# Folding the first layer's residual identity into the dequantised weight tiles, with reordered input splits and a reworked tile-release protocol

A Trainium2 kernel in raw Bass, reviewed for correctness before it was run.

## The reference

~~~python
import numpy as np
import jax
import jax.numpy as jnp
def _softmax(x, axis=-1):
    return jax.nn.softmax(x, axis=axis)
def _gelu(x):
    return jax.nn.gelu(x, approximate=True)
def _silu(x):
    return jax.nn.silu(x)
def _sigmoid(x):
    return jax.nn.sigmoid(x)
def _layernorm(x, axis=-1, eps=1e-05):
    m = jnp.mean(x, axis=axis, keepdims=True)
    v = jnp.var(x, axis=axis, keepdims=True)
    return (x - m) / jnp.sqrt(v + eps)
def _scatter_add(tgt, idx, src, axis=0):
    return tgt.at[idx].add(src)
def _segment_sum(src, seg, n):
    return jax.ops.segment_sum(src, seg, n)
kernel_name = 'mk_cond_resid_d2_seqx_r4_c8823d'
def setup_inputs(seed: int=0):
    np.random.seed(seed)
    _w = jnp.asarray
    def _rec_inputs():
        import jax
        import jax.numpy as jnp
        _rk = jax.random.key(seed)
        x = -0.000125 + 0.9999 * jax.random.normal(jax.random.fold_in(_rk, 1), (8, 256, 1024), jnp.float32)
        _lenS = 256 - jax.random.randint(jax.random.fold_in(_rk, 7), (8,), 0, max(1, 256 // 4) + 1, jnp.int32)
        _lenS2 = 256 - jax.random.randint(jax.random.fold_in(_rk, 8), (8,), 0, max(1, 256 // 4) + 1, jnp.int32)
        condB_codebook = -0.0625 + 0.715345 * jax.random.normal(jax.random.fold_in(_rk, 11), (8,), jnp.float32)
        itok_B_0_15 = jax.random.randint(jax.random.fold_in(_rk, 12), (8,), 0, 16, jnp.int32)
        return (x, condB_codebook, itok_B_0_15)
    x, condB_codebook, itok_B_0_15 = _rec_inputs()
    def _L0_cond_setup():
        import jax, jax.numpy as jnp
        import numpy as np
        GROUP = 128
        LORA_ALPHA = 32.0
        LORA_RANK = 64
        key = jax.random.key(seed)
        k1, k2, k3, k4 = jax.random.split(key, 4)
        O, I = (1024, 1024)
        x = jax.random.normal(k1, (4, 512, I), dtype=jnp.float32)
        weight = jax.random.normal(k2, (O, I), dtype=jnp.float32) * 0.02
        wg = weight.reshape(O, I // GROUP, GROUP)
        scale_log = jnp.log(jnp.clip(jnp.max(jnp.abs(wg), axis=2, keepdims=True), 1e-05))
        codebook = jnp.array([-1.0, -0.25, 0.0, 1.0], dtype=jnp.float32)
        lora_A = jax.random.normal(k3, (LORA_RANK, I), dtype=jnp.float32) * 0.02
        lora_B = jax.random.normal(k4, (O, LORA_RANK), dtype=jnp.float32) * 0.02
        return {'x': x, 'weight': weight, 'scale_log': scale_log, 'codebook': codebook, 'lora_A': lora_A, 'lora_B': lora_B}
    _L0_cond_all = _L0_cond_setup()
    _L0_cond_in = {k: v for k, v in _L0_cond_all.items() if k in ('weight', 'scale_log', 'lora_A', 'lora_B')}
    del _L0_cond_all
    def _L1_cond_setup():
        import jax, jax.numpy as jnp
        import numpy as np
        SCALING = 16.0 / 16
        key = jax.random.key(seed)
        k1, k2, k3, k4, k5 = jax.random.split(key, 5)
        B, S, D_IN, D_OUT, R, N_ADPT = (8, 512, 1024, 1024, 16, 16)
        x = jax.random.normal(k1, (B, S, D_IN), dtype=jnp.float32)
        adapter_indices = jax.random.randint(k2, (B,), 0, N_ADPT, dtype=jnp.int32)
        W = jax.random.normal(k3, (D_IN, D_OUT), dtype=jnp.float32) * 0.02
        lora_A = jax.random.normal(k4, (N_ADPT, D_IN, R), dtype=jnp.float32) * 0.02
        lora_B = jax.random.normal(k5, (N_ADPT, R, D_OUT), dtype=jnp.float32) * 0.02
        return {'x': x, 'adapter_indices': adapter_indices, 'W': W, 'lora_A': lora_A, 'lora_B': lora_B}
    _L1_cond_all = _L1_cond_setup()
    _L1_cond_in = {k: v for k, v in _L1_cond_all.items() if k in ('W', 'lora_A', 'lora_B')}
    del _L1_cond_all
    return {'x': x, 'condB_codebook': condB_codebook, 'itok_B_0_15': itok_B_0_15, 'L0_cond_weight': _L0_cond_in['weight'], 'L0_cond_scale_log': _L0_cond_in['scale_log'], 'L0_cond_lora_A': _L0_cond_in['lora_A'], 'L0_cond_lora_B': _L0_cond_in['lora_B'], 'L1_cond_W': _L1_cond_in['W'], 'L1_cond_lora_A': _L1_cond_in['lora_A'], 'L1_cond_lora_B': _L1_cond_in['lora_B']}
def reference(x, condB_codebook, itok_B_0_15, L0_cond_weight, L0_cond_scale_log, L0_cond_lora_A, L0_cond_lora_B, L1_cond_W, L1_cond_lora_A, L1_cond_lora_B):
    import jax
    import jax.numpy as jnp
    def _L0_cond_ref(x, weight, scale_log, codebook, lora_A, lora_B):
        import jax, jax.numpy as jnp
        import numpy as np
        GROUP = 128
        LORA_ALPHA = 32.0
        LORA_RANK = 64
        O, I = weight.shape
        lora_delta = lora_B @ lora_A * (LORA_ALPHA / LORA_RANK)
        cb = codebook / jnp.clip(jnp.max(jnp.abs(codebook)), 1e-08)
        scale = jnp.exp(scale_log)
        wg = (weight + lora_delta).reshape(O, I // GROUP, GROUP)
        normalized = wg / scale
        thresholds = (cb[:-1] + cb[1:]) * 0.5
        idx = jnp.searchsorted(thresholds, normalized, side='left')
        quantized = cb[idx]
        w = jax.lax.stop_gradient(quantized - normalized) + normalized
        w_q = (w * scale).reshape(O, I)
        w_eff = w_q + lora_delta
        return x @ w_eff.T
    def _L1_cond_ref(x, adapter_indices, W, lora_A, lora_B):
        import jax, jax.numpy as jnp
        import numpy as np
        SCALING = 16.0 / 16
        base_out = jnp.einsum('bsi,io->bso', x, W)
        A = lora_A[adapter_indices]
        Bm = lora_B[adapter_indices]
        xr = jnp.einsum('bsi,bir->bsr', x, A)
        lora_out = jnp.einsum('bsr,bro->bso', xr, Bm)
        return base_out + lora_out * SCALING
    x = x + _L0_cond_ref(x, L0_cond_weight, L0_cond_scale_log, condB_codebook, L0_cond_lora_A, L0_cond_lora_B)
    x = x + _L1_cond_ref(x, itok_B_0_15, L1_cond_W, L1_cond_lora_A, L1_cond_lora_B)
    return x
_drawn_inputs = setup_inputs
def setup_inputs(seed=0):
    import zlib
    import numpy as np
    out = dict(_drawn_inputs(seed))
    spreads = {}
    factors = {}
    for name, (base, spread) in spreads.items():
        noise = np.random.default_rng([zlib.crc32(name.encode()), seed]).standard_normal(out[name].shape)
        drawn = base * np.exp(spread * noise) if base else spread * noise
        out[name] = jnp.asarray(drawn.astype(out[name].dtype))
    for name, factor in factors.items():
        out[name] = (out[name] * factor).astype(out[name].dtype)
    return out
~~~

## The kernel before

This version passed the check below.

~~~python
import concourse.bass as bass
from concourse import mybir
from contextlib import ExitStack
P = 128
def two_layers(nc, xT, codebook, adapter, weightT, scale_log, lora0_a, lora0_bT, w1, lora1_a, lora1_b, out):
    f32, f32r, i32, u8 = mybir.dt.float32, mybir.dt.float32r, mybir.dt.int32, mybir.dt.uint8
    ALU, ACT, AX = mybir.AluOpType, mybir.ActivationFunctionType, mybir.AxisListType
    NB = xT.shape[0]
    D = w1.shape[0]
    DT = D // P
    TOK = xT.shape[2] // DT
    TT = TOK // P
    NA, R1, _ = lora1_b.shape
    R0 = lora0_bT.shape[0] // 2
    G = scale_log.shape[1] // DT
    HB = D // 2
    QI = 2
    QC = QI * P
    OP = 2
    NQ = DT // QI
    NJ = DT // OP
    STEPS = NQ * NJ
    SE = OP * QC
    NL = codebook.shape[1]
    assert 2 * R0 == P and NB * R1 == P and 8 * R1 == P and OP * QC == 512 and NL == 8 and G == DT
    ctx = ExitStack()
    def sem(name):
        return ctx.enter_context(nc.semaphore(name))
    def sb(stack, name, shape, dt):
        return stack.enter_context(nc.sbuf_tensor(name, shape, dt))
    with ctx:
        ids = sb(ctx, "ids", [1, NB], i32)
        NS = DT + 3
        early = ExitStack()
        stage = sb(early, "stage", [P, NS, D], f32)
        early.close()
        m_hi = sb(ctx, "m_hi", [P, DT, D], f32r)
        m_lo = sb(ctx, "m_lo", [P, DT, D], f32r)
        u_hi = sb(ctx, "u_hi", [P, DT, NB * R1], f32r)
        u_lo = sb(ctx, "u_lo", [P, DT, NB * R1], f32r)
        one = ExitStack()
        a0_hi = sb(one, "a0_hi", [P, D], f32r)
        a0_lo = sb(one, "a0_lo", [P, D], f32r)
        b0_hl = sb(one, "b0_hl", [P, D], f32r)
        delta = sb(one, "delta", [P, 4, SE], f32)
        wraw = sb(one, "wraw", [P, 2, OP, QC], f32)
        norm = sb(one, "norm", [P, 3, SE], f32)
        quan = sb(one, "quan", [P, 3, SE], f32)
        upper = sb(one, "upper", [P, SE], f32)
        mask = sb(one, "mask", [P, 2, NL - 1, SE], u8)
        a1_hi = sb(one, "a1_hi", [P, DT, NB * R1], f32r)
        a1_lo = sb(one, "a1_lo", [P, DT, NB * R1], f32r)
        ident = sb(one, "ident", [P, P], f32)
        ident_r = sb(one, "ident_r", [P, P], f32r)
        cbn = sb(one, "cbn", [P, NL], f32)
        cbt = sb(one, "cbt", [P, NL], f32)
        cbmax = sb(one, "cbmax", [P, 2], f32)
        thr = sb(one, "thr", [P, NL - 1], f32)
        brk = sb(one, "brk", [P, NL - 1], f32)
        negbrk = sb(one, "negbrk", [P, NL - 1], f32)
        scale = sb(one, "scale", [P, DT * G], f32)
        rscale = sb(one, "rscale", [P, DT * G], f32)
        ex = sb(one, "ex", [P, 3, DT * G], f32)
        ki = sb(one, "ki", [P, 2, DT * G], i32)
        kb = sb(one, "kb", [P, 2, DT * G], i32)
        weff_hi = sb(one, "weff_hi", [P, 3, OP, QC], f32r)
        weff_lo = sb(one, "weff_lo", [P, 3, OP, QC], f32r)
        ut = sb(one, "ut", [P, QC], f32)
        w_hi = sb(one, "w_hi", [P, DT, D], f32r)
        w_lo = sb(one, "w_lo", [P, DT, D], f32r)
        one.close()
        x_raw = sb(ctx, "x_raw", [P, 2, DT * TOK], f32)
        b_raw = sb(ctx, "b_raw", [P, D], f32)
        x_hi = sb(ctx, "x_hi", [P, 2, DT, TOK], f32r)
        x_lo = sb(ctx, "x_lo", [P, 2, DT, TOK], f32r)
        b_hl = sb(ctx, "b_hl", [P, 2, D], f32r)
        u_st = sb(ctx, "u_st", [P, 2, DT, 4, 2, R1], f32r)
        p_hl = sb(ctx, "p_hl", [P, 2, TOK], f32r)
        y = sb(ctx, "y", [P, 2, D], f32)
        acc = [ctx.enter_context(nc.psum_tensor(f"acc{i}", [P, HB], f32)) for i in range(4)]
        ps_u = ctx.enter_context(nc.psum_tensor("ps_u", [P, HB], f32))
        ps_t = ctx.enter_context(nc.psum_tensor("ps_t", [P, HB], f32))
        ps_d = [ctx.enter_context(nc.psum_tensor(f"ps_d{i}", [P, OP, QC], f32)) for i in range(2)]
        codebook_in = sem("codebook_in")
        scale_log_in = sem("scale_log_in")
        ids_in = sem("ids_in")
        staged_in = [sem(f"staged_in{i}") for i in range(NS)]
        rest_in = [sem(f"rest_in{i}") for i in range(2)]
        weight_in = [sem(f"weight_in{i}") for i in range(2)]
        x_in = [sem(f"x_in{i}") for i in range(2)]
        b_in = sem("b_in")
        y_out = [sem(f"y_out{i}") for i in range(2)]
        ident_made = sem("ident_made")
        brk_ready = sem("brk_ready")
        scale_ready = sem("scale_ready")
        diag_added = sem("diag_added")
        hi_made = sem("hi_made")
        lo_made_v = sem("lo_made_v")
        lo_made_g = sem("lo_made_g")
        vchain = sem("vchain")
        last_chain = sem("last_chain")
        gchain = sem("gchain")
        delta_mm = sem("delta_mm")
        delta_sb = sem("delta_sb")
        wsum = sem("wsum")
        norm_ready = sem("norm_ready")
        mask_ready = sem("mask_ready")
        upper_started = sem("upper_started")
        select_done = sem("select_done")
        weff_ready = sem("weff_ready")
        weff_ready_v = sem("weff_ready_v")
        weff_hi_ready = sem("weff_hi_ready")
        weff_lo_ready = sem("weff_lo_ready")
        weff_lo_ready_v = sem("weff_lo_ready_v")
        weff_used = sem("weff_used")
        m_acc = sem("m_acc")
        m_hi_ready = sem("m_hi_ready")
        m_lo_ready = sem("m_lo_ready")
        ut_mm = sem("ut_mm")
        ut_sb = sem("ut_sb")
        u_back = sem("u_back")
        u_hi_ready = sem("u_hi_ready")
        u_lo_ready = sem("u_lo_ready")
        x_hi_ready = sem("x_hi_ready")
        x_lo_ready = sem("x_lo_ready")
        b_hi_ready = sem("b_hi_ready")
        b_lo_ready = sem("b_lo_ready")
        u_st_ready = sem("u_st_ready")
        p_mm = sem("p_mm")
        p_hi_ready = sem("p_hi_ready")
        p_lo_ready = sem("p_lo_ready")
        y_mm = sem("y_mm")
        y_act = sem("y_act")
        y_dve = sem("y_dve")
        block = ctx.enter_context(nc.Block())
        B0, A0, A1 = [("b0", 0), ("b0", 1)], [("a0", 0), ("a0", 1)], ("a1", 0)
        W = [("w", t) for t in range(DT)]
        SLOT = {"b0": 0, "a0": 1, "a1": 2, "w": 3}
        SPLITS = [B0[0], A0[0], B0[1], W[0], A0[1], W[1], W[2], W[3], A1] + W[4:]
        BY_POOL = [B0[0], A0[0], B0[1], W[0], W[3], W[5]]
        BY_VECTOR = [A0[1], W[1], W[2], A1, W[4], W[6], W[7]]
        MASK_ORDER = [0, 4, 1, 5, 2, 6, 3]
        LAST = STEPS - 1
        def slot(piece):
            return SLOT[piece[0]] + (piece[1] if piece[0] == "w" else 0)
        def columns(piece):
            return (slice(0, QC), slice(QC, D))[piece[1]] if piece[0] in ("a0", "b0") else slice(0, D)
        def staged(piece, rows=slice(0, P)):
            s = stage[rows, slot(piece), columns(piece)]
            return s.rearrange("p (b t r) -> p t b r", b=NB, t=DT) if piece == A1 else s
        def split_to(piece, t, rows=slice(0, P)):
            if piece == A1:
                return t[:].rearrange("p t (b r) -> p t b r", b=NB)
            return t[rows, piece[1], :] if piece[0] == "w" else t[rows, columns(piece)]
        HIGH_OF = {"b0": b0_hl, "a0": a0_hi, "a1": a1_hi, "w": w_hi}
        LOW_OF = {"b0": b0_hl, "a0": a0_lo, "a1": a1_lo, "w": w_lo}
        def stage_wait(eng, piece):
            loads = NB if piece == A1 else 1
            done = staged_in[slot(piece)] if piece[1] == 0 or piece[0] == "w" else rest_in[slot(piece)]
            eng.wait_ge(done, 16 * loads)
        def high_wait(eng, piece):
            eng.wait_ge(hi_made, SPLITS.index(piece) + 1)
        def low_wait(eng, piece):
            if piece in BY_POOL:
                eng.wait_ge(lo_made_g, BY_POOL.index(piece) + 1)
            else:
                eng.wait_ge(lo_made_v, BY_VECTOR.index(piece) + 1)
        def scales(t, k):
            q, j = k // NJ, k % NJ
            t = t[:].rearrange("p (t g) -> p t g", g=G)[:, j * OP:(j + 1) * OP, q * QI:(q + 1) * QI]
            return t.unsqueeze(3).broadcast_to([P, OP, QI, P])
        def weff_wait(eng, k):
            eng.wait_ge(weff_ready, min(k + 1, LAST))
            if k == LAST:
                eng.wait_ge(weff_ready_v, 1)
        def weff_lo_wait(eng, k):
            eng.wait_ge(weff_lo_ready, min(k + 1, LAST))
            if k == LAST:
                eng.wait_ge(weff_lo_ready_v, 1)
        def y_bank(b, tt, h):
            if b == 0 and tt == 0:
                return ps_d[h][:].rearrange("p t c -> p (t c)")
            return acc[2 * tt + h][:]
        @block.sync
        def _(sp):
            def load_factor(name, src, n):
                done = (staged_in, rest_in)[n][SLOT[name]]
                c = columns((name, n))
                sp.dma_start(stage[:, SLOT[name], c], src[:, c]).then_inc(done, 16)
            def load_w(t):
                sp.dma_start(stage[:, slot(W[t]), :], w1[t * P:(t + 1) * P, :]).then_inc(staged_in[slot(W[t])], 16)
            def load_a1(b):
                e = sp.value_load(ids[0:1, b:b + 1], min_val=0, max_val=NA - 1)
                sp.dma_start(stage[:, slot(A1), b * DT * R1:(b + 1) * DT * R1],
                             lora1_a[bass.ds(e, 1), :, :].rearrange("a p c -> (a p) c")
                             ).then_inc(staged_in[slot(A1)], 16)
            def load_weight(k):
                q, j = k // NJ, k % NJ
                if k >= 2:
                    sp.wait_ge(wsum, k - 1)
                sp.dma_start(wraw[:, k % 2, :, :], weightT[j, :, :, q * QC:(q + 1) * QC]
                             ).then_inc(weight_in[k % 2], 16)
            load_factor("b0", lora0_bT, 0)
            load_factor("a0", lora0_a, 0)
            sp.dma_start(ex[:, 0, :], scale_log).then_inc(scale_log_in, 16)
            sp.dma_start(cbt[:], codebook).then_inc(codebook_in, 16)
            load_factor("b0", lora0_bT, 1)
            load_weight(0)
            load_w(0)
            load_weight(1)
            load_factor("a0", lora0_a, 1)
            sp.dma_start(ids[:], adapter).then_inc(ids_in, 16)
            for t in range(1, 4):
                load_w(t)
            sp.wait_ge(ids_in, 16)
            for b in range(NB):
                load_a1(b)
                if b % 2:
                    load_w(4 + b // 2)
                if b == 1:
                    load_weight(2)
            for k in range(3, STEPS):
                load_weight(k)
            def load_x(b, slot):
                sp.dma_start(x_raw[:, slot, :], xT[bass.ds(b, 1), :, :].rearrange(
                    "b p c -> (b p) c")).then_inc(x_in[slot], 16)
            def load_b(b):
                e = sp.value_load(ids[0:1, b:b + 1], min_val=0, max_val=NA - 1)
                src = lora1_b[bass.ds(e, 1), :, :].rearrange("a r n -> (a r) n")
                for g in range(P // R1):
                    sp.dma_start(b_raw[g * R1:(g + 1) * R1, :], src).then_inc(b_in, 16)
            def store(b, tt, done):
                sp.wait_ge(y_act, done)
                sp.wait_ge(y_dve, done)
                sp.dma_start(out[bass.ds(b * TT + tt, 1), :, :].rearrange("t p n -> (t p) n"),
                             y[:, tt, :]).then_inc(y_out[tt], 16)
            sp.wait_ge(delta_mm, STEPS)
            load_x(0, 0)
            weff_wait(sp, LAST)
            load_x(1, 1)
            load_b(0)
            for b in range(NB):
                if b + 1 < NB:
                    sp.wait_ge(b_hi_ready, b + 1)
                    sp.wait_ge(b_lo_ready, b + 1)
                    load_b(b + 1)
                if b + 2 < NB:
                    sp.wait_ge(x_hi_ready, b + 1)
                    sp.wait_ge(x_lo_ready, b + 1)
                    load_x(b + 2, b % 2)
                for tt in range(TT):
                    store(b, tt, b * TT + tt + 1)
            for tt in range(TT):
                sp.wait_ge(y_out[tt], 16 * NB)
        @block.gpsimd
        def _(pool):
            g = nc.gpsimd
            chain = [0]
            def link(ins):
                chain[0] += 1
                ins.then_inc(gchain, 1)
                pool.wait_ge(gchain, chain[0])
            link(g.memset(ident[:], 0.0))
            g.affine_select(out=ident[:], in_=ident[:], compare_op=ALU.not_equal, fill=1.0, base=0,
                            pattern=[[-1, P]], channel_multiplier=1).then_inc(ident_made, 1)
            pool.wait_ge(ident_made, 1)
            def diag(t):
                stage_wait(pool, W[t])
                d = stage[:, slot(W[t]), t * P:(t + 1) * P]
                g.tensor_tensor(d, d, ident[:], ALU.add).then_inc(diag_added, 1)
            def low(piece, rows=slice(0, P)):
                high_wait(pool, piece)
                g.tensor_tensor(split_to(piece, LOW_OF[piece[0]], rows), staged(piece, rows),
                                split_to(piece, HIGH_OF[piece[0]], rows).bitcast(f32),
                                ALU.subtract).then_inc(lo_made_g, 1)
            low(B0[0], slice(R0, P))
            low_wait(pool, B0[0])
            low(A0[0])
            low_wait(pool, A0[0])
            low(B0[1], slice(R0, P))
            low_wait(pool, B0[1])
            diag(0)
            low(W[0])
            for t in range(1, 4):
                diag(t)
            def low_weff(k):
                pool.wait_ge(weff_hi_ready, k + 1)
                if k >= 3:
                    pool.wait_ge(weff_used, k - 2)
                g.tensor_tensor(weff_lo[:, k % 3, :, :].rearrange("p t c -> p (t c)"), quan[:, k % 3, :],
                                weff_hi[:, k % 3, :, :].rearrange("p t c -> p (t c)").bitcast(f32),
                                ALU.subtract).then_inc(weff_lo_ready, 1)
            def dequantise(k):
                v = quan[:, k % 3, :]
                pool.wait_ge(select_done, 8 * (k + 1))
                link(g.tensor_tensor(v, v, norm[:, k % 3, :], ALU.subtract))
                link(g.tensor_tensor(v, v, norm[:, k % 3, :], ALU.add))
                v4 = v.rearrange("p (t g c) -> p t g c", t=OP, g=QI)
                link(g.tensor_tensor(v4, v4, scales(scale, k), ALU.mult))
                pool.wait_ge(delta_sb, k + 1)
                g.tensor_tensor(v, v, delta[:, k % 4, :], ALU.add).then_inc(weff_ready, 1)
            pool.wait_ge(scale_ready, 1)
            for k in range(LAST):
                if k:
                    low_weff(k - 1)
                dequantise(k)
                if k in (0, 1):
                    diag(2 * k + 4)
                    diag(2 * k + 5)
                if k in (1, 2):
                    low(W[2 * k + 1])
            low_weff(LAST - 1)
        @block.scalar
        def _(act):
            a = nc.scalar
            def high(piece):
                stage_wait(act, piece)
                if piece[0] == "w":
                    act.wait_ge(diag_added, piece[1] + 1)
                a.activation(split_to(piece, HIGH_OF[piece[0]]), staged(piece), ACT.Copy).then_inc(hi_made, 1)
            def copy_delta(k):
                act.wait_ge(delta_mm, k + 1)
                if k >= 4:
                    act.wait_ge(weff_ready, k - 3)
                a.activation(delta[:, k % 4, :], ps_d[k % 2][:].rearrange("p t c -> p (t c)"), ACT.Copy,
                             scale=0.5).then_inc(delta_sb, 1)
            def masks(k, order):
                act.wait_ge(norm_ready, k + 1)
                if k >= 2:
                    act.wait_ge(select_done, 8 * (k - 1))
                for i in order:
                    a.activation(mask[:, k % 2, i, :], norm[:, k % 3, :], ACT.Sign,
                                 bias=negbrk[:, i:i + 1]).then_inc(mask_ready, 1)
            def start_upper(k):
                if k:
                    act.wait_ge(select_done, 8 * k)
                a.activation(upper[:], cbn[:, 4:5].broadcast_to([P, SE]), ACT.Copy).then_inc(upper_started, 1)
            def high_weff(k):
                weff_wait(act, k)
                if k >= 3:
                    act.wait_ge(weff_used, k - 2)
                    act.wait_ge(weff_lo_ready, k - 2)
                a.activation(weff_hi[:, k % 3, :, :].rearrange("p t c -> p (t c)"), quan[:, k % 3, :],
                             ACT.Copy).then_inc(weff_hi_ready, 1)
            def high_m(q, bank):
                act.wait_ge(m_acc, 4 * q + bank + 1)
                a.activation(m_hi[:, q * QI + bank // 2, bank % 2 * HB:(bank % 2 + 1) * HB], acc[bank][:],
                             ACT.Copy).then_inc(m_hi_ready, 1)
            def take_ut(q):
                act.wait_ge(ut_mm, q + 1)
                if q:
                    act.wait_ge(u_back, q)
                a.activation(ut[:], ps_u[:, 0:QC], ACT.Copy).then_inc(ut_sb, 1)
            def high_u(q):
                act.wait_ge(u_back, q + 1)
                a.activation(u_hi[:, q * QI:(q + 1) * QI, :],
                             ps_t[:, 0:QC].rearrange("p (t c) -> p t c", t=QI), ACT.Copy).then_inc(u_hi_ready, 1)
            high(B0[0])
            high(A0[0])
            act.wait_ge(ident_made, 1)
            a.activation(ident_r[:], ident[:], ACT.Copy).then_inc(ident_made, 1)
            high(B0[1])
            copy_delta(0)
            high(W[0])
            copy_delta(1)
            act.wait_ge(brk_ready, 1)
            for k in range(STEPS + 1):
                if 2 <= k + 2 < STEPS:
                    if k:
                        copy_delta(k + 2)
                ended = k - NJ - 2 if k < STEPS and k >= NJ + 2 else -1
                q = ended // NJ if ended >= 0 and ended % NJ == 0 else None
                if k < STEPS:
                    masks(k, MASK_ORDER[:1])
                    start_upper(k)
                    masks(k, MASK_ORDER[1:3])
                    if q is not None:
                        high_m(q, 2)
                    masks(k, MASK_ORDER[3:5])
                    if k == 1:
                        high_weff(0)
                    masks(k, MASK_ORDER[5:6])
                    if q is not None:
                        high_m(q, 3)
                    masks(k, MASK_ORDER[6:])
                if q is not None:
                    take_ut(q)
                if k == 0:
                    copy_delta(2)
                    high(A0[1])
                    high(W[1])
                before = k + 1 - NJ - 2
                q = before // NJ if 0 <= before and before % NJ == 0 and k + 1 < STEPS else None
                if q is not None:
                    high_m(q, 0)
                if k >= 2:
                    high_weff(k - 1)
                if q is not None:
                    high_m(q, 1)
                if k >= NJ and k % NJ == 0 and k // NJ >= 2:
                    high_u(k // NJ - 2)
                if 1 <= k < NJ:
                    high(W[2 * k])
                    high(W[2 * k + 1])
                if k == 1:
                    high(A1)
            def high_x(b):
                act.wait_ge(x_in[b % 2], 16 * (b // 2 + 1))
                if b >= 2:
                    act.wait_ge(y_mm, 2 * TT * (b - 1))
                if b == 1:
                    weff_lo_wait(act, LAST)
                a.activation(x_hi[:, b % 2, :, :].rearrange("p t c -> p (t c)"), x_raw[:, b % 2, :],
                             ACT.Copy).then_inc(x_hi_ready, 1)
            def high_b(b):
                act.wait_ge(b_in, 16 * (P // R1) * (b + 1))
                if b >= 2:
                    act.wait_ge(y_mm, 2 * TT * (b - 1))
                a.activation(b_hl[:, b % 2, :], b_raw[:], ACT.Copy).then_inc(b_hi_ready, 1)
            def stack_u(b):
                if b >= 2:
                    act.wait_ge(p_mm, b - 1)
                for c, u in enumerate((u_hi, u_lo)):
                    src = u[:, :, b * R1:(b + 1) * R1].bitcast(f32).unsqueeze(2).broadcast_to([P, DT, 4, R1])
                    a.activation(u_st[:, b % 2, :, :, c, :], src, ACT.Copy).then_inc(u_st_ready, 1)
            high_x(0)
            take_ut(NQ - 1)
            for bank in range(4):
                high_m(NQ - 1, bank)
            high_u(NQ - 1)
            act.wait_ge(u_hi_ready, NQ)
            act.wait_ge(u_lo_ready, NQ)
            stack_u(0)
            high_b(0)
            for b in range(NB):
                if b + 1 < NB:
                    high_x(b + 1)
                    stack_u(b + 1)
                act.wait_ge(p_mm, b + 1)
                if b >= 2:
                    act.wait_ge(y_mm, 2 * TT * (b - 1))
                a.activation(p_hl[:, b % 2, :], ps_u[:, 0:TOK], ACT.Copy).then_inc(p_hi_ready, 1)
                if b + 1 < NB:
                    high_b(b + 1)
                for tt in range(TT):
                    act.wait_ge(y_mm, 2 * (b * TT + tt) + 1)
                    if b:
                        act.wait_ge(y_out[tt], 16 * b)
                    a.activation(y[:, tt, 0:HB], y_bank(b, tt, 0), ACT.Copy).then_inc(y_act, 1)
        @block.vector
        def _(dve):
            v = nc.vector
            chain = [0]
            def low(piece):
                high_wait(dve, piece)
                v.tensor_tensor(split_to(piece, LOW_OF[piece[0]]), staged(piece),
                                split_to(piece, HIGH_OF[piece[0]]).bitcast(f32),
                                ALU.subtract).then_inc(lo_made_v, 1)
            def turn(ins):
                chain[0] += 1
                ins.then_inc(vchain, 1)
                if chain[0] > 1:
                    dve.wait_ge(vchain, chain[0] - 1)
            x_, r_, p_ = ex[:, 0, :], ex[:, 1, :], ex[:, 2, :]
            def horner(c):
                return v.scalar_tensor_tensor(out=p_, in0=p_, scalar=c, in1=r_, op0=ALU.add, op1=ALU.mult)
            dve.wait_ge(scale_log_in, 16)
            dve.wait_ge(codebook_in, 16)
            turn(v.tensor_scalar(x_, x_, -104.0, 89.5, ALU.max, ALU.min))
            turn(v.tensor_scalar(cbn[:], cbt[:], -1.0, None, ALU.mult))
            turn(v.tensor_scalar(ki[:, 1, :], x_, 1.4426950408889634, None, ALU.mult))
            turn(v.tensor_tensor(cbn[:], cbn[:], cbt[:], ALU.max))
            turn(v.tensor_copy(p_, ki[:, 1, :]))
            turn(v.reduce_max(cbmax[:, 0:1], cbn[:], AX.X))
            turn(v.scalar_tensor_tensor(out=r_, in0=p_, scalar=-0.693359375, in1=x_, op0=ALU.mult, op1=ALU.add))
            turn(v.tensor_scalar(cbmax[:, 0:1], cbmax[:, 0:1], 1e-8, None, ALU.max))
            turn(v.scalar_tensor_tensor(out=r_, in0=p_, scalar=2.12194440e-4, in1=r_, op0=ALU.mult, op1=ALU.add))
            turn(v.reciprocal(cbmax[:, 1:2], cbmax[:, 0:1]))
            turn(v.tensor_scalar(p_, r_, 1.0 / 5040, None, ALU.mult))
            turn(v.tensor_scalar(cbn[:], cbt[:], cbmax[:, 1:2], None, ALU.mult))
            turn(horner(1.0 / 720))
            turn(v.tensor_tensor(thr[:], cbn[:, 0:NL - 1], cbn[:, 1:NL], ALU.add))
            turn(horner(1.0 / 120))
            turn(v.tensor_scalar(thr[:], thr[:], 0.5, None, ALU.mult))
            turn(horner(1.0 / 24))
            turn(v.tensor_copy(brk[:, 3:4], thr[:, 3:4]))
            turn(horner(1.0 / 6))
            turn(v.tensor_tensor(brk[:, 1:2], thr[:, 1:2], brk[:, 3:4], ALU.min))
            turn(horner(0.5))
            turn(v.tensor_tensor(brk[:, 5:6], thr[:, 5:6], brk[:, 3:4], ALU.max))
            turn(horner(1.0))
            turn(v.tensor_scalar(ki[:, 0, :], ki[:, 1, :], 1, None, ALU.arith_shift_right))
            turn(v.tensor_scalar(p_, p_, 1.0, None, ALU.add))
            turn(v.tensor_tensor(ki[:, 1, :], ki[:, 1, :], ki[:, 0, :], ALU.subtract))
            turn(v.tensor_tensor(brk[:, 2:5:2], thr[:, 2:5:2], brk[:, 1:4:2], ALU.max))
            turn(v.tensor_scalar(kb[:], ki[:], 127.0, None, ALU.add))
            turn(v.tensor_tensor(brk[:, 2:5:2], brk[:, 2:5:2], brk[:, 3:6:2], ALU.min))
            turn(v.tensor_scalar(kb[:], kb[:], 23, None, ALU.logical_shift_left))
            turn(v.tensor_tensor(brk[:, 0:1], thr[:, 0:1], brk[:, 1:2], ALU.min))
            turn(v.tensor_tensor(p_, p_, kb[:, 0, :].bitcast(f32), ALU.mult))
            turn(v.tensor_tensor(brk[:, 6:7], thr[:, 6:7], brk[:, 5:6], ALU.max))
            turn(v.tensor_tensor(scale[:], p_, kb[:, 1, :].bitcast(f32), ALU.mult))
            v.tensor_scalar(negbrk[:], brk[:], -1.0, None, ALU.mult).then_inc(brk_ready, 1)
            dve.wait_ge(vchain, chain[0])
            v.reciprocal(rscale[:], scale[:]).then_inc(scale_ready, 1)
            dve.wait_ge(scale_ready, 1)
            def add_weight(k):
                dve.wait_ge(delta_sb, k + 1)
                dve.wait_ge(weight_in[k % 2], 16 * (k // 2 + 1))
                if k >= 3:
                    dve.wait_ge(weff_ready, k - 2)
                v.tensor_tensor(norm[:, k % 3, :], delta[:, k % 4, :],
                                wraw[:, k % 2, :, :].rearrange("p t c -> p (t c)"), ALU.add).then_inc(wsum, 1)
            def over_scale(k):
                dve.wait_ge(wsum, k + 1)
                n4 = norm[:, k % 3, :].rearrange("p (t g c) -> p t g c", t=OP, g=QI)
                v.tensor_tensor(n4, n4, scales(rscale, k), ALU.mult).then_inc(norm_ready, 1)
            def start_lower(k):
                if k >= 3:
                    dve.wait_ge(weff_lo_ready, k - 2)
                    dve.wait_ge(weff_hi_ready, k - 2)
                v.tensor_copy(quan[:, k % 3, :], cbn[:, 0:1].broadcast_to([P, SE])).then_inc(select_done, 1)
            def select(k, between=lambda: None):
                lower = quan[:, k % 3, :]
                for n, i in enumerate(MASK_ORDER):
                    dve.wait_ge(mask_ready, 7 * k + n + 1)
                    if n == 1:
                        dve.wait_ge(upper_started, k + 1)
                    else:
                        dve.wait_ge(select_done, 8 * k + max(n, 1) + (i == 3))
                    dst = upper[:] if i > 3 else lower
                    data = upper[:] if i == 3 else cbn[:, i + 1:i + 2].broadcast_to([P, SE])
                    v.copy_predicated(dst, mask[:, k % 2, i, :], data).then_inc(select_done, 1)
                    if n == 3:
                        between()
            def dequantise_last():
                k = LAST
                t = quan[:, k % 3, :]
                t4 = t.rearrange("p (t g c) -> p t g c", t=OP, g=QI)
                dve.wait_ge(select_done, 8 * (k + 1))
                v.tensor_tensor(t, t, norm[:, k % 3, :], ALU.subtract).then_inc(last_chain, 1)
                dve.wait_ge(last_chain, 1)
                v.tensor_tensor(t, t, norm[:, k % 3, :], ALU.add).then_inc(last_chain, 1)
                dve.wait_ge(last_chain, 2)
                v.tensor_tensor(t4, t4, scales(scale, k), ALU.mult).then_inc(last_chain, 1)
                dve.wait_ge(last_chain, 3)
                v.tensor_tensor(t, t, delta[:, k % 4, :], ALU.add).then_inc(weff_ready_v, 1)
                dve.wait_ge(weff_hi_ready, k + 1)
                dve.wait_ge(weff_used, k - 2)
                v.tensor_tensor(weff_lo[:, k % 3, :, :].rearrange("p t c -> p (t c)"), t,
                                weff_hi[:, k % 3, :, :].rearrange("p t c -> p (t c)").bitcast(f32),
                                ALU.subtract).then_inc(weff_lo_ready_v, 1)
            def low_m(q, bank):
                dve.wait_ge(m_hi_ready, 4 * q + bank + 1)
                i, h = q * QI + bank // 2, slice(bank % 2 * HB, (bank % 2 + 1) * HB)
                v.tensor_tensor(m_lo[:, i, h], acc[bank][:], m_hi[:, i, h].bitcast(f32),
                                ALU.subtract).then_inc(m_lo_ready, 1)
            def low_u(q):
                dve.wait_ge(u_hi_ready, q + 1)
                v.tensor_tensor(u_lo[:, q * QI:(q + 1) * QI, :],
                                ps_t[:, 0:QC].rearrange("p (t c) -> p t c", t=QI),
                                u_hi[:, q * QI:(q + 1) * QI, :].bitcast(f32), ALU.subtract).then_inc(u_lo_ready, 1)
            add_weight(0)
            over_scale(0)
            for k in range(STEPS):
                if k + 1 < STEPS:
                    add_weight(k + 1)
                start_lower(k)
                if k + 1 < STEPS:
                    over_scale(k + 1)
                if k >= NJ + 2 and (k - 2) % NJ == 0:
                    q = (k - 2) // NJ - 1
                    select(k, lambda: (low_m(q, 2), low_m(q, 3)))
                else:
                    select(k)
                if k >= NJ + 1 and (k - 1) % NJ == 0:
                    q = (k - 1) // NJ - 1
                    low_m(q, 0)
                    low_m(q, 1)
                if k < NJ:
                    for piece in ([A0[1], W[1]], [W[2], A1], [W[4]], [W[6], W[7]])[k]:
                        low(piece)
                if k >= NJ and k % NJ == 0 and k // NJ >= 2:
                    low_u(k // NJ - 2)
            dequantise_last()
            def low_x(b):
                dve.wait_ge(x_hi_ready, b + 1)
                v.tensor_tensor(x_lo[:, b % 2, :, :].rearrange("p t c -> p (t c)"), x_raw[:, b % 2, :],
                                x_hi[:, b % 2, :, :].rearrange("p t c -> p (t c)").bitcast(f32),
                                ALU.subtract).then_inc(x_lo_ready, 1)
            def low_b(b):
                dve.wait_ge(b_hi_ready, b + 1)
                v.tensor_tensor(b_hl[P // 2:P, b % 2, :], b_raw[P // 2:P, :],
                                b_hl[P // 2:P, b % 2, :].bitcast(f32), ALU.subtract).then_inc(b_lo_ready, 1)
            low_u(NQ - 2)
            low_x(0)
            for bank in range(4):
                low_m(NQ - 1, bank)
            low_u(NQ - 1)
            low_b(0)
            for b in range(NB):
                if b + 1 < NB:
                    low_x(b + 1)
                dve.wait_ge(p_hi_ready, b + 1)
                for g in (1, 3):
                    s = slice(32 * g, 32 * g + 32)
                    v.tensor_tensor(p_hl[s, b % 2, :], ps_u[s, 0:TOK], p_hl[s, b % 2, :].bitcast(f32),
                                    ALU.subtract).then_inc(p_lo_ready, 1)
                if b + 1 < NB:
                    low_b(b + 1)
                for tt in range(TT):
                    dve.wait_ge(y_mm, 2 * (b * TT + tt) + 2)
                    if b:
                        dve.wait_ge(y_out[tt], 16 * b)
                    v.tensor_copy(y[:, tt, HB:D], y_bank(b, tt, 1)).then_inc(y_dve, 1)
        @block.tensor
        def _(pe):
            t_ = nc.tensor
            def delta_product(k):
                q, j = k // NJ, k % NJ
                if k >= 2:
                    pe.wait_ge(delta_sb, k - 1)
                for t in range(OP):
                    rows = b0_hl[:, (j * OP + t) * P:(j * OP + t + 1) * P]
                    for n, a0 in enumerate((a0_hi, a0_lo)):
                        last = t_.matmul(ps_d[k % 2][:, t, :], rows, a0[:, q * QC:(q + 1) * QC],
                                         start=(n == 0), stop=(n == 1))
                last.then_inc(delta_mm, 1)
            def w_ready(t):
                high_wait(pe, W[t])
                low_wait(pe, W[t])
            def accumulate_u(k):
                q, j = k // NJ, k % NJ
                first, last_step = j == 0, j == NJ - 1
                if k == 0:
                    low_wait(pe, A1)
                if first and q:
                    pe.wait_ge(ut_sb, q)
                for t in range(OP):
                    o = j * OP + t
                    hi, lo = weff_hi[:, k % 3, t, :], weff_lo[:, k % 3, t, :]
                    t_.matmul(ps_u[:, 0:QC], a1_hi[:, o, :], hi, start=first and t == 0, stop=False)
                    t_.matmul(ps_u[:, 0:QC], a1_lo[:, o, :], hi, start=False, stop=False)
                    last = t_.matmul(ps_u[:, 0:QC], a1_hi[:, o, :], lo, start=False, stop=False)
                if k < LAST:
                    last.then_inc(weff_used, 1)
                if last_step:
                    for i in range(QI):
                        for n, a1 in enumerate((a1_hi, a1_lo)):
                            last = t_.matmul(ps_u[:, i * P:(i + 1) * P], a1[:, q * QI + i, :], ident_r[:],
                                             start=False, stop=(i == QI - 1 and n == 1))
                    last.then_inc(ut_mm, 1)
            def accumulate(k):
                q, j = k // NJ, k % NJ
                first, last_step = j == 0, j == NJ - 1
                pe.wait_ge(weff_hi_ready, k + 1)
                weff_lo_wait(pe, k)
                if q == 0:
                    for t in range(OP):
                        w_ready(j * OP + t)
                if k == LAST:
                    accumulate_u(k)
                for i in range(QI):
                    for h in range(2):
                        if first and q:
                            pe.wait_ge(m_hi_ready, 4 * (q - 1) + 2 * i + h + 1)
                            pe.wait_ge(m_lo_ready, 4 * (q - 1) + 2 * i + h + 1)
                        bank, cols = acc[2 * i + h][:], slice(h * HB, (h + 1) * HB)
                        for t in range(OP):
                            o = j * OP + t
                            hi = weff_hi[:, k % 3, t, i * P:(i + 1) * P]
                            lo = weff_lo[:, k % 3, t, i * P:(i + 1) * P]
                            t_.matmul(bank, hi, w_hi[:, o, cols], start=first and t == 0, stop=False)
                            t_.matmul(bank, hi, w_lo[:, o, cols], start=False, stop=False)
                            t_.matmul(bank, lo, w_hi[:, o, cols], start=False, stop=False)
                        if last_step:
                            t_.matmul(bank, ident_r[:], w_hi[:, q * QI + i, cols], start=False, stop=False)
                            t_.matmul(bank, ident_r[:], w_lo[:, q * QI + i, cols], start=False,
                                      stop=True).then_inc(m_acc, 1)
                if k < LAST:
                    accumulate_u(k)
            def turn_u(q):
                pe.wait_ge(ut_sb, q + 1)
                if q:
                    pe.wait_ge(u_lo_ready, q)
                for i in range(QI):
                    last = t_.transpose(ps_t[:, i * P:(i + 1) * P], ut[:, i * P:(i + 1) * P], ident[:])
                last.then_inc(u_back, 1)
            high_wait(pe, A0[0])
            low_wait(pe, A0[0])
            low_wait(pe, B0[0])
            delta_product(0)
            high_wait(pe, B0[1])
            low_wait(pe, B0[1])
            for k in range(1, 4):
                delta_product(k)
            high_wait(pe, A0[1])
            low_wait(pe, A0[1])
            delta_product(4)
            pe.wait_ge(ident_made, 2)
            for k in range(STEPS):
                if k + 5 < STEPS:
                    delta_product(k + 5)
                accumulate(k)
                if k >= NJ and k % NJ == 0:
                    turn_u(k // NJ - 1)
            turn_u(NQ - 1)
            def tokens_times_u(b):
                s = b % 2
                pe.wait_ge(u_st_ready, 2 * (b + 1))
                if b:
                    pe.wait_ge(p_lo_ready, 2 * b)
                    pe.wait_ge(p_hi_ready, b)
                for i in range(DT):
                    ust = u_st[:, s, i, :, :, :].rearrange("p a c r -> p (a c r)")
                    for n, xx in enumerate((x_hi, x_lo)):
                        last = t_.matmul(ps_u[:, 0:TOK], ust, xx[:, s, i, :], start=(i == 0 and n == 0),
                                         stop=(i == DT - 1 and n == 1))
                last.then_inc(p_mm, 1)
            def tokens_times_m(b, tt, h, tiles):
                s, tok, cols = b % 2, slice(tt * P, (tt + 1) * P), slice(h * HB, (h + 1) * HB)
                bank = y_bank(b, tt, h)
                for i in tiles:
                    t_.matmul(bank, x_hi[:, s, i, tok], m_hi[:, i, cols], start=(i == 0), stop=False)
                    t_.matmul(bank, x_hi[:, s, i, tok], m_lo[:, i, cols], start=False, stop=False)
                    t_.matmul(bank, x_lo[:, s, i, tok], m_hi[:, i, cols], start=False, stop=False)
            def add_lora(b, tt, h):
                s, tok, cols = b % 2, slice(tt * P, (tt + 1) * P), slice(h * HB, (h + 1) * HB)
                pe.wait_ge(p_lo_ready, 2 * (b + 1))
                pe.wait_ge(b_lo_ready, b + 1)
                t_.matmul(y_bank(b, tt, h), p_hl[:, s, tok], b_hl[:, s, cols], start=False,
                          stop=True).then_inc(y_mm, 1)
            pe.wait_ge(x_hi_ready, 1)
            pe.wait_ge(x_lo_ready, 1)
            pe.wait_ge(delta_sb, STEPS)
            for h in range(2):
                tokens_times_m(0, 0, h, range(DT - QI))
            pe.wait_ge(m_hi_ready, 4 * NQ)
            pe.wait_ge(m_lo_ready, 4 * NQ)
            for h in range(2):
                tokens_times_m(0, 0, h, range(DT - QI, DT))
            for h in range(2):
                tokens_times_m(0, 1, h, range(DT))
            tokens_times_u(0)
            for tt in range(TT):
                for h in range(2):
                    add_lora(0, tt, h)
            for b in range(1, NB):
                pe.wait_ge(x_hi_ready, b + 1)
                pe.wait_ge(x_lo_ready, b + 1)
                tokens_times_u(b)
                for tt in range(TT):
                    for h in range(2):
                        pe.wait_ge(y_dve if h else y_act, TT * (b - 1) + tt + 1)
                        tokens_times_m(b, tt, h, range(DT))
                        add_lora(b, tt, h)
def kernel(x, condB_codebook, itok_B_0_15, L0_cond_weight, L0_cond_scale_log, L0_cond_lora_A,
           L0_cond_lora_B, L1_cond_W, L1_cond_lora_A, L1_cond_lora_B):
    import numpy as np
    import concourse.bacc as bacc
    from concourse import mybir
    from concourse.bass_utils import run_bass_kernel_spmd
    B, S, D = x.shape
    T = D // P
    NA, _, R = L1_cond_lora_A.shape
    laid = {
        "xT": np.asarray(x).reshape(B, S, T, P).transpose(0, 3, 2, 1).reshape(B, P, T * S),
        "codebook": np.tile(np.asarray(condB_codebook)[None, :], (P, 1)),
        "adapter": np.asarray(itok_B_0_15).reshape(1, B),
        "weight": np.asarray(L0_cond_weight).reshape(T // 2, 2, P, D).transpose(0, 2, 1, 3),
        "scale_log": np.asarray(L0_cond_scale_log).reshape(T, P, -1).transpose(1, 0, 2).reshape(P, -1),
        "lora0_a": np.tile(np.asarray(L0_cond_lora_A), (2, 1)),
        "lora0_bT": np.tile(np.asarray(L0_cond_lora_B).T, (2, 1)),
        "w1": np.asarray(L1_cond_W),
        "lora1_a": np.asarray(L1_cond_lora_A).reshape(NA, T, P, R).transpose(0, 2, 1, 3).reshape(NA, P, T * R),
        "lora1_b": np.asarray(L1_cond_lora_B),
    }
    nc = bacc.Bacc("TRN2", target_bir_lowering=False, num_devices=1)
    arrays, args = {}, []
    for name, a in laid.items():
        a = np.ascontiguousarray(a)
        arrays[name] = a
        args.append(nc.dram_tensor(name, a.shape, mybir.dt.from_np(a.dtype), kind="ExternalInput").ap())
    args.append(nc.dram_tensor("y_out", (B * S // P, P, D), mybir.dt.float32, kind="ExternalOutput").ap())
    two_layers(nc, *args)
    r = run_bass_kernel_spmd(nc, [arrays], core_ids=[0])
    return r.results[0]["y_out"].reshape(B, S, D)
~~~

## The change

The first residual used to be added by TensorE, through matmuls against a rounded identity `ident_r` at the end of each column group. This version adds `ident` directly to the diagonal blocks of the effective weight before its high/low split, so those matmuls and `ident_r` disappear. `accumulate_u` moves ahead of the main products in every closing step, so `ut_mm` fires earlier, and a weight slot used in a closing step is released through `m_acc`. The startup loads are reordered, and the split of the second part of `lora0_a` moves from VectorE to GpSimd.

~~~diff
--- before.py
+++ after.py
@@ -50,9 +50,8 @@
         mask = sb(one, "mask", [P, 2, NL - 1, SE], u8)
         a1_hi = sb(one, "a1_hi", [P, DT, NB * R1], f32r)
         a1_lo = sb(one, "a1_lo", [P, DT, NB * R1], f32r)
         ident = sb(one, "ident", [P, P], f32)
-        ident_r = sb(one, "ident_r", [P, P], f32r)
         cbn = sb(one, "cbn", [P, NL], f32)
         cbt = sb(one, "cbt", [P, NL], f32)
         cbmax = sb(one, "cbmax", [P, 2], f32)
         thr = sb(one, "thr", [P, NL - 1], f32)
@@ -135,11 +134,11 @@
         block = ctx.enter_context(nc.Block())
         B0, A0, A1 = [("b0", 0), ("b0", 1)], [("a0", 0), ("a0", 1)], ("a1", 0)
         W = [("w", t) for t in range(DT)]
         SLOT = {"b0": 0, "a0": 1, "a1": 2, "w": 3}
-        SPLITS = [B0[0], A0[0], B0[1], W[0], A0[1], W[1], W[2], W[3], A1] + W[4:]
-        BY_POOL = [B0[0], A0[0], B0[1], W[0], W[3], W[5]]
-        BY_VECTOR = [A0[1], W[1], W[2], A1, W[4], W[6], W[7]]
+        SPLITS = [B0[0], A0[0], B0[1], A0[1], W[0], W[1], W[2], W[3], A1] + W[4:]
+        BY_POOL = [B0[0], A0[0], B0[1], A0[1], W[0], W[3], W[5]]
+        BY_VECTOR = [W[1], W[2], A1, W[4], W[6], W[7]]
         MASK_ORDER = [0, 4, 1, 5, 2, 6, 3]
         LAST = STEPS - 1
         def slot(piece):
             return SLOT[piece[0]] + (piece[1] if piece[0] == "w" else 0)
@@ -172,8 +171,13 @@
         def weff_wait(eng, k):
             eng.wait_ge(weff_ready, min(k + 1, LAST))
             if k == LAST:
                 eng.wait_ge(weff_ready_v, 1)
+        def weff_used_wait(eng, k):
+            if k % NJ == NJ - 1:
+                eng.wait_ge(m_acc, 4 * (k // NJ + 1))
+            else:
+                eng.wait_ge(weff_used, k - k // NJ + 1)
         def weff_lo_wait(eng, k):
             eng.wait_ge(weff_lo_ready, min(k + 1, LAST))
             if k == LAST:
                 eng.wait_ge(weff_lo_ready_v, 1)
@@ -199,17 +203,17 @@
                 if k >= 2:
                     sp.wait_ge(wsum, k - 1)
                 sp.dma_start(wraw[:, k % 2, :, :], weightT[j, :, :, q * QC:(q + 1) * QC]
                              ).then_inc(weight_in[k % 2], 16)
+            sp.dma_start(ex[:, 0, :], scale_log).then_inc(scale_log_in, 16)
+            sp.dma_start(cbt[:], codebook).then_inc(codebook_in, 16)
             load_factor("b0", lora0_bT, 0)
             load_factor("a0", lora0_a, 0)
-            sp.dma_start(ex[:, 0, :], scale_log).then_inc(scale_log_in, 16)
-            sp.dma_start(cbt[:], codebook).then_inc(codebook_in, 16)
+            load_weight(0)
             load_factor("b0", lora0_bT, 1)
-            load_weight(0)
+            load_factor("a0", lora0_a, 1)
             load_w(0)
             load_weight(1)
-            load_factor("a0", lora0_a, 1)
             sp.dma_start(ids[:], adapter).then_inc(ids_in, 16)
             for t in range(1, 4):
                 load_w(t)
             sp.wait_ge(ids_in, 16)
@@ -279,15 +283,16 @@
             low_wait(pool, A0[0])
             low(B0[1], slice(R0, P))
             low_wait(pool, B0[1])
             diag(0)
+            low(A0[1])
             low(W[0])
             for t in range(1, 4):
                 diag(t)
             def low_weff(k):
                 pool.wait_ge(weff_hi_ready, k + 1)
                 if k >= 3:
-                    pool.wait_ge(weff_used, k - 2)
+                    weff_used_wait(pool, k - 3)
                 g.tensor_tensor(weff_lo[:, k % 3, :, :].rearrange("p t c -> p (t c)"), quan[:, k % 3, :],
                                 weff_hi[:, k % 3, :, :].rearrange("p t c -> p (t c)").bitcast(f32),
                                 ALU.subtract).then_inc(weff_lo_ready, 1)
             def dequantise(k):
@@ -297,9 +302,15 @@
                 link(g.tensor_tensor(v, v, norm[:, k % 3, :], ALU.add))
                 v4 = v.rearrange("p (t g c) -> p t g c", t=OP, g=QI)
                 link(g.tensor_tensor(v4, v4, scales(scale, k), ALU.mult))
                 pool.wait_ge(delta_sb, k + 1)
-                g.tensor_tensor(v, v, delta[:, k % 4, :], ALU.add).then_inc(weff_ready, 1)
+                last = g.tensor_tensor(v, v, delta[:, k % 4, :], ALU.add)
+                if k // NJ == k % NJ:
+                    link(last)
+                    for t in range(OP):
+                        c = slice((t * QI + t) * P, (t * QI + t + 1) * P)
+                        last = g.tensor_tensor(v[:, c], v[:, c], ident[:], ALU.add)
+                last.then_inc(weff_ready, 1)
             pool.wait_ge(scale_ready, 1)
             for k in range(LAST):
                 if k:
                     low_weff(k - 1)
@@ -337,9 +348,9 @@
                 a.activation(upper[:], cbn[:, 4:5].broadcast_to([P, SE]), ACT.Copy).then_inc(upper_started, 1)
             def high_weff(k):
                 weff_wait(act, k)
                 if k >= 3:
-                    act.wait_ge(weff_used, k - 2)
+                    weff_used_wait(act, k - 3)
                     act.wait_ge(weff_lo_ready, k - 2)
                 a.activation(weff_hi[:, k % 3, :, :].rearrange("p t c -> p (t c)"), quan[:, k % 3, :],
                              ACT.Copy).then_inc(weff_hi_ready, 1)
             def high_m(q, bank):
@@ -356,12 +367,11 @@
                 a.activation(u_hi[:, q * QI:(q + 1) * QI, :],
                              ps_t[:, 0:QC].rearrange("p (t c) -> p t c", t=QI), ACT.Copy).then_inc(u_hi_ready, 1)
             high(B0[0])
             high(A0[0])
-            act.wait_ge(ident_made, 1)
-            a.activation(ident_r[:], ident[:], ACT.Copy).then_inc(ident_made, 1)
             high(B0[1])
             copy_delta(0)
+            high(A0[1])
             high(W[0])
             copy_delta(1)
             act.wait_ge(brk_ready, 1)
             for k in range(STEPS + 1):
@@ -386,9 +396,8 @@
                 if q is not None:
                     take_ut(q)
                 if k == 0:
                     copy_delta(2)
-                    high(A0[1])
                     high(W[1])
                 before = k + 1 - NJ - 2
                 q = before // NJ if 0 <= before and before % NJ == 0 and k + 1 < STEPS else None
                 if q is not None:
@@ -543,11 +552,17 @@
                 v.tensor_tensor(t, t, norm[:, k % 3, :], ALU.add).then_inc(last_chain, 1)
                 dve.wait_ge(last_chain, 2)
                 v.tensor_tensor(t4, t4, scales(scale, k), ALU.mult).then_inc(last_chain, 1)
                 dve.wait_ge(last_chain, 3)
-                v.tensor_tensor(t, t, delta[:, k % 4, :], ALU.add).then_inc(weff_ready_v, 1)
+                v.tensor_tensor(t, t, delta[:, k % 4, :], ALU.add).then_inc(last_chain, 1)
+                dve.wait_ge(last_chain, 4)
+                dve.wait_ge(ident_made, 1)
+                for i in range(OP):
+                    c = slice((i * QI + i) * P, (i * QI + i + 1) * P)
+                    last = v.tensor_tensor(t[:, c], t[:, c], ident[:], ALU.add)
+                last.then_inc(weff_ready_v, 1)
                 dve.wait_ge(weff_hi_ready, k + 1)
-                dve.wait_ge(weff_used, k - 2)
+                weff_used_wait(dve, k - 3)
                 v.tensor_tensor(weff_lo[:, k % 3, :, :].rearrange("p t c -> p (t c)"), t,
                                 weff_hi[:, k % 3, :, :].rearrange("p t c -> p (t c)").bitcast(f32),
                                 ALU.subtract).then_inc(weff_lo_ready_v, 1)
             def low_m(q, bank):
@@ -577,9 +592,9 @@
                     q = (k - 1) // NJ - 1
                     low_m(q, 0)
                     low_m(q, 1)
                 if k < NJ:
-                    for piece in ([A0[1], W[1]], [W[2], A1], [W[4]], [W[6], W[7]])[k]:
+                    for piece in ([W[1]], [W[2], A1], [W[4]], [W[6], W[7]])[k]:
                         low(piece)
                 if k >= NJ and k % NJ == 0 and k // NJ >= 2:
                     low_u(k // NJ - 2)
             dequantise_last()
@@ -640,26 +655,20 @@
                     o = j * OP + t
                     hi, lo = weff_hi[:, k % 3, t, :], weff_lo[:, k % 3, t, :]
                     t_.matmul(ps_u[:, 0:QC], a1_hi[:, o, :], hi, start=first and t == 0, stop=False)
                     t_.matmul(ps_u[:, 0:QC], a1_lo[:, o, :], hi, start=False, stop=False)
-                    last = t_.matmul(ps_u[:, 0:QC], a1_hi[:, o, :], lo, start=False, stop=False)
-                if k < LAST:
-                    last.then_inc(weff_used, 1)
-                if last_step:
-                    for i in range(QI):
-                        for n, a1 in enumerate((a1_hi, a1_lo)):
-                            last = t_.matmul(ps_u[:, i * P:(i + 1) * P], a1[:, q * QI + i, :], ident_r[:],
-                                             start=False, stop=(i == QI - 1 and n == 1))
-                    last.then_inc(ut_mm, 1)
+                    last = t_.matmul(ps_u[:, 0:QC], a1_hi[:, o, :], lo, start=False,
+                                     stop=last_step and t == OP - 1)
+                last.then_inc(ut_mm if last_step else weff_used, 1)
             def accumulate(k):
                 q, j = k // NJ, k % NJ
                 first, last_step = j == 0, j == NJ - 1
                 pe.wait_ge(weff_hi_ready, k + 1)
                 weff_lo_wait(pe, k)
                 if q == 0:
                     for t in range(OP):
                         w_ready(j * OP + t)
-                if k == LAST:
+                if last_step:
                     accumulate_u(k)
                 for i in range(QI):
                     for h in range(2):
                         if first and q:
@@ -671,14 +680,13 @@
                             hi = weff_hi[:, k % 3, t, i * P:(i + 1) * P]
                             lo = weff_lo[:, k % 3, t, i * P:(i + 1) * P]
                             t_.matmul(bank, hi, w_hi[:, o, cols], start=first and t == 0, stop=False)
                             t_.matmul(bank, hi, w_lo[:, o, cols], start=False, stop=False)
-                            t_.matmul(bank, lo, w_hi[:, o, cols], start=False, stop=False)
+                            last = t_.matmul(bank, lo, w_hi[:, o, cols], start=False,
+                                             stop=last_step and t == OP - 1)
                         if last_step:
-                            t_.matmul(bank, ident_r[:], w_hi[:, q * QI + i, cols], start=False, stop=False)
-                            t_.matmul(bank, ident_r[:], w_lo[:, q * QI + i, cols], start=False,
-                                      stop=True).then_inc(m_acc, 1)
-                if k < LAST:
+                            last.then_inc(m_acc, 1)
+                if not last_step:
                     accumulate_u(k)
             def turn_u(q):
                 pe.wait_ge(ut_sb, q + 1)
                 if q:
@@ -696,9 +704,9 @@
                 delta_product(k)
             high_wait(pe, A0[1])
             low_wait(pe, A0[1])
             delta_product(4)
-            pe.wait_ge(ident_made, 2)
+            pe.wait_ge(ident_made, 1)
             for k in range(STEPS):
                 if k + 5 < STEPS:
                     delta_product(k + 5)
                 accumulate(k)
~~~

## The check

The check is the build for the chip, then a run in the instruction-level simulator with its race detector on. The run must end, and the outputs must be finite and agree with the reference within bounds. The ways it can end:

A. it passes
B. a data race: two accesses to the same memory (SBUF, PSUM or DRAM) that nothing orders, a PSUM bank conflict among them
C. a semaphore race: a wait that different increments can meet, or an increment or clear that is not ordered with a wait and can change what the wait sees
D. deadlock or hang: instructions wait on each other for ever, whether the build finds the cycle, the simulator stops, or the run times out
E. NaN or inf turns up in an output or on the way
F. wrong values: finite, but they differ from the reference by more than the check allows
G. a read of memory that was never written or still holds another tile's data, or an access out of bounds
H. the build refuses the kernel: no space, an operand or instruction that the hardware rules do not allow, or a check of the builder such as low-precision accumulation
I. the chip stops the program with an error

## The review, before the run

Constants: DT=8, QI=OP=2, QC=256, NQ=NJ=4, STEPS=16, LAST=15, SE=512.

**Diagonal placement.** `quan` for step k holds row (2j+t)·128+p and column 256q+c. The diagonal therefore needs j=q and c=128t+p, which is flat index 384t+p. The slice `(t * QI + t) * P` gives 0:128 and 384:512. The condition `k // NJ == k % NJ` selects k=0, 5, 10 on Pool, and k=15 is handled in `dequantise_last`. All eight blocks are covered once. `norm` and the masks are finished before the add, so quantisation is untouched.

**Same-engine ordering.** Pool calls `link(last)` after the delta add, so the in-place identity adds see finished data. VectorE uses `last_chain` 4 the same way and also waits for `ident_made`. The two identity adds touch disjoint columns.

Only the second add carries `weff_ready` or `weff_ready_v`, so the first relies on in-order completion. Both adds use all 128 partitions, so each GpSimd core finishes its share of the first before the second. The Trainium skill's GPSIMD Engine Reference says an instruction completes when all eight cores are done. The passing version already relied on ordered completions: back-to-back `diag(1..3)` on `diag_added`, `turn` on VectorE, and unsignalled matmuls on PE. This place deserves the least trust.

**Weight slot release.** `weff_used` now rises only in the 12 non-closing steps. `k - k // NJ + 1` gives 1, 2, 3 for k=0..2, 4 for k=4, and 10 for k=12, matching the increments. For k=3, 7, 11 the wait is `m_acc` 4, 8, 12. In those steps `accumulate_u` precedes the bank products on PE, so the fourth bank's increment covers every read of the slot. The callers pass k-3, which matches three slots.

**Split counts.** ACT issues B0[0], A0[0], B0[1], A0[1], W0, W1, W2, W3, A1, W4..W7, the order of `SPLITS`. Pool issues B0[0], A0[0], B0[1], A0[1], W0, W3, W5, the order of `BY_POOL`. VectorE issues W1, W2, A1, W4, W6, W7, so A1 is count 3. All waits derive from these lists. A0[1] and W0 are adjacent on `lo_made_g`, but they are same-engine and full-partition.

**Deadlock.** `high(W[0])` needs `diag(0)`, which Pool issues before `low(A0[1])`; that needs only `high(A0[1])`, already issued by ACT. `load_weight(0)` and `load_weight(1)` have no wait. `high_weff(6)` needs `m_acc` 4 from step 3, which depends on W6/W7 lows at VectorE k=3 and on nothing later. No cycle appears.

**`ident_made`.** It has one increment now, and every wait is for 1. No use of `ident_r` remains.

**PSUM groups.** `start` stays on the first matmul of each group. `stop` moves to the last low product in the closing step. `ut_mm` reaches 4 and `m_acc` reaches 16. `ps_u` is rewritten only after `ut_sb`.

**Aliased SBUF.** Removing `ident_r` shifts everything after `ident` down by 512 bytes per partition, under the later tensors.
- `b_hl` slot 0 ends at 57344 and now covers roughly the first 64 bytes of `weff_hi` slot 0, which step 15 uses. `high_b(0)` follows `high_m(3, 3)`, which waits `m_acc` 16, so those reads are over.
- `u_st` slot 1 now reaches the head of `ut`. `stack_u(1)` follows the `u_back` wait in `high_u(NQ - 1)`.
- `p_hl` slot 0 now reaches the head of `w_hi`. Its write waits for `p_mm`.
- `ident` itself lies under `b_hl` slot 0. Its last readers, the step-15 add and `turn_u(3)`, precede `high_b(0)` through `m_acc` and `u_back`.
- Stage slot 1 lies under `m_hi[1]`. Pool's new read for A0[1] is ordered through PE's `low_wait` before any `m_acc`.

**Numerics.** 1+w is rounded to fp32, about 6e-8, then split high/low as before. Only low×low is dropped. No new inf or NaN source appears.

**Build.** SBUF use shrinks, and the new operands are plain fp32 slices of matching [128,128] shape.

Chances: A 0.89, B 0.05, C 0.01, D 0.02, E 0.00, F 0.02, G 0.00, H 0.01, I 0.00.

Forecast: A

## The result

The version passed the check.

## Why

The run passed; the rest is read from the code. No slip below was run.

**Identity placement.** With OP=QI=2 and QC=256, weight row (2j+t)·128+p meets column 256q+c on the diagonal only when j=q and c=128t+p. The condition `k // NJ == k % NJ` picks steps 0, 5 and 10 on Pool, and `dequantise_last` takes step 15. The slice `c = slice((t * QI + t) * P, (t * QI + t + 1) * P)` gives 0:128 and 384:512, so all eight blocks are reached once. Slicing at t·P would put the second identity at 128:256, off the diagonal, and the values would be wrong.

**In-place adds.** Pool closes the delta add with `link(last)`; VectorE uses `last_chain` 4 followed by `dve.wait_ge(ident_made, 1)`. Without `link(last)` and `last_chain` 4, the identity add would read a delta sum that no semaphore orders before it. In the diagonal steps `weff_ready` and `weff_ready_v` now rise only on the second identity add, so the high split cannot start after the delta add alone.

On VectorE the chain wait also places the reads of `norm` slot 0 and `delta` slot 3 before `weff_ready_v`. Both slots lie under later tensors: `x_hi` slot 0 covers the former and `b_raw` the latter. `high_x(0)` follows `high_weff(15)` on ScalarE, and `load_b(0)` follows `weff_wait(sp, LAST)`.

**Slot release.** `weff_used` rises in the 12 non-closing steps only. `weff_used_wait` asks for `k - k // NJ + 1`: 1, 2, 3 for steps 0 to 2, 4 for step 4, 10 for step 12. Those are the counts after those steps.

Keeping the old `weff_used, k - 2` would hang. `high_weff(12)` would want 10, steps 0 to 11 raise 9, and the tenth comes from step 12, which waits for `weff_hi_ready` 13.

**Closing steps.** There `accumulate_u` runs before the bank products, so `ut_mm` says nothing about their reads of the slot. The release is `eng.wait_ge(m_acc, 4 * (k // NJ + 1))`, the increment on the last matmul of the fourth bank. A release through `ut_mm` would not itself cover those matmuls. In this schedule ScalarE has also waited for the same `m_acc` count in `high_m(q, 3)`, one loop iteration before the `high_weff` that overwrites the slot, and Pool's `low_weff` follows that `high_weff` through `weff_hi_ready`.

**Split lists.** ScalarE issues A0[1] between B0[1] and W[0], as `SPLITS` now says. Pool and VectorE follow `BY_POOL` and `BY_VECTOR`. A list that disagreed with the issue order would let a wait pass on another piece's increment.

**Aliases.** Dropping `ident_r` moves the later tensors of the `one` stack down 512 bytes per partition. With 32-byte padding and offsets counted from the end of `u_lo`, `b_hl` slot 0 (53248 to 57344) meets `weff_hi` from 57280, `u_st` slot 1 meets the first 64 bytes of `ut`, and `p_hl` slot 0 those of `w_hi`. `m_acc` 16, `u_back` 4 and `p_mm` 1 come before the respective writes.

**Numerics.** 1+w is rounded once in fp32 and then split. The part lost in that rounding is at most near 6e-8, and the check accepted it.

**Not settled.** The first identity add of each pair has no signal of its own. The pass shows that the detector accepted this, not on which rule. The exact padding of small tensors and the margin to the bounds are not shown. Whether the change is faster is not shown either.

## On a chip

The first identity add of each pair is covered only by the semaphore on the second, so a chip run also rests on in-order completion within GpSimd and within VectorE. The Trainium skill's GPSIMD Engine Reference says each core starts its next instruction after finishing its own share of the previous one, and both adds span the same partitions, which favours the code. No chip run is shown, so timing, the rounding of float32r on silicon and the real overlap of engines stay open.

## The review in hindsight

The forecast was right. The deciding step was counting `weff_used` as 12 increments and matching each wait to it, together with the remark that in closing steps "`accumulate_u` precedes the bank products on PE, so the fourth bank's increment covers every read of the slot". That closed both the hang and the early-release suspicion. Recomputing the SBUF layout after `ident_r` was removed was the other useful step, because the diff shows no line for those new overlaps.

One gap is real but small. The step-15 delta add lost its `weff_ready_v` increment, and the review did not walk what that signal protects beyond the high split: `norm` slot 0 under `x_hi` slot 0, and `delta` slot 3 under `b_raw`. Both stay safe through `dve.wait_ge(last_chain, 4)`, so the outcome is unchanged.

It placed least trust in the unsignalled first identity add, and the run accepted it. Its support there was partly an analogy with `diag(1..3)` in the passing version, which is fair evidence for the simulator and less for a chip.

## What to carry to other kernels

When an increment is removed from some trips of a loop, recount every wait on that semaphore trip by trip, and find for the skipped trips a signal that fires after the last read of the buffer. When work moves ahead of other work inside a step, ask of each signal which reads it still covers. When a buffer is deleted from a stack of overlaid allocations, recompute the addresses behind it, because new overlaps can appear without a line in the diff.
